# A change to a kernel

A Trainium2 kernel in raw Bass. Each change is traced through the code before it is run; then its result is given, and at the end why.

## The inputs

From the reference program:

~~~python
kernel_name = 'mk_seq_preln_d1_jaxref_r2_7b48f2'
_drawn_inputs = setup_inputs
def setup_inputs(seed: int=0):
    np.random.seed(seed)
    _w = jnp.asarray
    def _L0_attn_setup():
        import jax, jax.numpy as jnp
        import numpy as np
        D_MODEL = 512
        D_STATE = 128
        key = jax.random.key(seed)
        ks = jax.random.split(key, 16)
        dm, ds = (D_MODEL, D_STATE)
        def lin(kw, kb, out_f, in_f):
            bound = 1.0 / np.sqrt(in_f)
            W = jax.random.uniform(kw, (out_f, in_f), jnp.float32, -bound, bound)
            b = jax.random.uniform(kb, (out_f,), jnp.float32, -bound, bound)
            return (W, b)
        x = jax.random.normal(ks[0], (8, 1024, dm), jnp.float32)
        A = jax.random.normal(ks[1], (ds, ds), jnp.float32) * 0.05
        B_w, B_b = lin(ks[2], ks[3], ds, dm)
        C_w, C_b = lin(ks[4], ks[5], dm, ds)
        D_w, D_b = lin(ks[6], ks[7], dm, dm)
        s_w1, s_b1 = lin(ks[8], ks[9], dm // 2, dm)
        s_w2, s_b2 = lin(ks[10], ks[11], ds, dm // 2)
        g_w, g_b = lin(ks[12], ks[13], dm, dm)
        return {'x': x, 'A': A, 'B_w': B_w, 'B_b': B_b, 'C_w': C_w, 'C_b': C_b, 'D_w': D_w, 'D_b': D_b, 's_w1': s_w1, 's_b1': s_b1, 's_w2': s_w2, 's_b2': s_b2, 'g_w': g_w, 'g_b': g_b}
    _L0_attn_in = _L0_attn_setup()
    def _L0_ffn_setup():
        import jax, jax.numpy as jnp
        import numpy as np
        B, S, H, E = (2, 4096, 512, 8)
        SCALE = 0.5
        key = jax.random.key(seed)
        k1, k2 = jax.random.split(key)
        x = jax.random.normal(k1, (B, S, H), dtype=jnp.float32)
        gate_w = jax.random.normal(k2, (E, H), dtype=jnp.float32) * 0.02
        coeff = SCALE * (1.0 + 0.05 * jnp.arange(E, dtype=jnp.float32))
        expert_w = coeff[:, None, None] * jnp.eye(H, dtype=jnp.float32)
        return {'x': x, 'gate_w': gate_w, 'expert_w': expert_w}
    _L0_ffn_in = _L0_ffn_setup()
    _d = {'L0_attn_x': _L0_attn_in['x'], 'L0_attn_A': _L0_attn_in['A'], 'L0_attn_B_w': _L0_attn_in['B_w'], 'L0_attn_B_b': _L0_attn_in['B_b'], 'L0_attn_C_w': _L0_attn_in['C_w'], 'L0_attn_C_b': _L0_attn_in['C_b'], 'L0_attn_D_w': _L0_attn_in['D_w'], 'L0_attn_D_b': _L0_attn_in['D_b'], 'L0_attn_s_w1': _L0_attn_in['s_w1'], 'L0_attn_s_b1': _L0_attn_in['s_b1'], 'L0_attn_s_w2': _L0_attn_in['s_w2'], 'L0_attn_s_b2': _L0_attn_in['s_b2'], 'L0_attn_g_w': _L0_attn_in['g_w'], 'L0_attn_g_b': _L0_attn_in['g_b'], 'L0_ffn_gate_w': _L0_ffn_in['gate_w'], 'L0_ffn_expert_w': _L0_ffn_in['expert_w']}
    _x0 = _d['L0_attn_x']
    _d['L0_attn_x'] = jax.random.normal(jax.random.fold_in(jax.random.key(seed), 1), (2, 4096, 512), dtype=_x0.dtype)
    del _x0
    return _d
def setup_inputs(seed=0):
    import zlib
    import numpy as np
    out = dict(_drawn_inputs(seed))
    spreads = {}
    factors = {'L0_attn_B_b': 8.0,
     'L0_attn_D_b': 4.368,
     'L0_attn_s_w1': 6.165,
     'L0_attn_s_b1': 46.174,
     'L0_attn_s_w2': 6.0,
     'L0_attn_s_b2': 64.0,
     'L0_attn_g_b': 8.0}
    for name, (base, spread) in spreads.items():
        noise = np.random.default_rng([zlib.crc32(name.encode()), seed]).standard_normal(out[name].shape)
        drawn = base * np.exp(spread * noise) if base else spread * noise
        out[name] = jnp.asarray(drawn.astype(out[name].dtype))
    for name, factor in factors.items():
        out[name] = (out[name] * factor).astype(out[name].dtype)
    return out
~~~

## The kernel

This version passes the check below. Parts that the changes do not touch are left out, as marked.

~~~python
import concourse.bass as bass
from concourse import mybir
from contextlib import ExitStack
def preln_ssm_moe_kernel(nc, x, A, B_w, B_b, C_w, C_b, D_w, D_b, s_w1, s_b1, s_w2, s_b2, g_w, g_b,
                         gate_w, expert_w, out):
    f32, f32r, bf16, i32 = mybir.dt.float32, mybir.dt.float32r, mybir.dt.bfloat16, mybir.dt.int32
    ALU, ACT, AX = mybir.AluOpType, mybir.ActivationFunctionType, mybir.AxisListType
    P = 128
    NB, S, D = x.shape
    NS = A.shape[0]
    DH = s_w1.shape[0]
    E = expert_w.shape[0]
    KD, KH = D // P, DH // P
    EPS = 1e-5
    TB = 512
    SB = TB // NB
    NT = TB // P
    NBLK = NB * S // TB
    LASTB = NBLK - 1
    J = 2
    PAIRS = SB // J
    CW = PAIRS * NB
    CH = PAIRS // 2
    CHUNK = 2 * J
    LEVELS = [2 ** i for i in range((CH - 1).bit_length())]
    NSTEP = 3 + len(LEVELS) + 1
    POWERS = [1, J] + [CHUNK * o for o in LEVELS]
    RW = D + 4
    SHIFT, RSTD, TID, GAIN = D, D + 1, D + 2, D + 3
    REG = NB * S + P
    DUMMY = E * REG
    SLOTS = NB * S // P + E - 1
    OOB = NB * S
    RING = 3
    M = 4
    FULL = SLOTS // M
    EARLY = ((NBLK - 2) * TB // P - (E - 1)) // M
    FIRST = EARLY * M
    TABLE = max(FIRST, SLOTS - FIRST)
    SC_RANK, SC_COUNT, SC_TURN = 2 * NT * E, 3 * NT * E, 2 * P
    x_t = [x[n].rearrange("(b t p) d -> b p t d", t=SB // P, p=P) for n in range(NB)]
    out_rows = out.rearrange("n s d -> (n s) d")
    routed = nc.dram_tensor("routed_rows", (DUMMY + P, RW), f32, kind="Internal").ap()
    def wait(eng, sem, value):
        if not isinstance(value, int) or value > 0:
            eng.wait_ge(sem, value)
    with ExitStack() as keep:
        def psum(name):
            return keep.enter_context(nc.psum_tensor(name, [P, 512], f32))
        def sem(name):
            return keep.enter_context(nc.semaphore(name))
        def kb(name, shape, dt=f32):
            return keep.enter_context(nc.sbuf_tensor(name, shape, dt))
        Y = [psum(f"y{i}") for i in range(NT)]
        G, TP, SA, SC = psum("gates"), psum("turned"), psum("scan"), psum("scores")
        XT_BANKS = [SA, TP, SC, G]
        raw = kb("raw_weights", [P, RING, KD, D])
        ident = kb("ident", [P, P])
        tri, ones = kb("strictly_before", [P, P], bf16), kb("ones", [P, P], bf16)
# ... lines 60 to 64 left out
        xrow = [kb(f"x1_rows{q}", [P, NT, RW]) for q in range(2)]
        yb = kb("y_biased", [P, NT, D])
        x2T = kb("x1T_hi", [P, KD, 2 * P], f32r), kb("x1T_lo", [P, KD, 2 * P], f32r)
        scT = kb("scoresT", [2 * E, 2 * P])
        gateT = kb("gateT", [P, KD, 2, E], f32r)
# ... lines 70 to 78 left out
        scores = kb("score_sums", [P, NT, E])
# ... lines 80 to 88 left out
        upto, before, shift = kb("taken_upto", [1, E]), kb("taken_before", [1, E]), kb("taken_shift", [1, E])
# ... lines 90 to 97 left out
        with ExitStack() as main:
            def sb(name, shape, dt=f32):
                return main.enter_context(nc.sbuf_tensor(name, shape, dt))
            def pair(name, shape):
                return sb(name + "_hi", shape, f32r), sb(name + "_lo", shape, f32r)
# ... lines 103 to 105 left out
            AT = pair("A_powers", [P, len(POWERS), NS])
# ... lines 107 to 111 left out
            silu = sb("silu", [P, KH, TB])
            sT = pair("siluT", [P, KH, TB])
            sel = sb("select", [P, TB])
            z = sb("z", [P, J, PAIRS, NB])
            zp = pair("z_half", [P, CW])
            hT = pair("hT", [P, TB])
        with ExitStack() as later:
            We = [later.enter_context(nc.sbuf_tensor("expert" + h, [P, E, KD, D], f32r)) for h in ("_hi", "_lo")]
        first_of, last_of = (z[:, j].rearrange("p c n -> p (c n)") for j in range(J))
        middle, end = (z[:, J - 1].rearrange("p (c a) n -> p a c n", a=2)[:, a] for a in range(2))
        powT, powP = yb[:].rearrange("p t d -> p (t d)"), gate[:].rearrange("p t d -> p (t d)")
        raw_C, raw_A, raw_gate = powT[:, 10 * NS:14 * NS], powT[:, 14 * NS:15 * NS], powP[0:E, 8 * NS:8 * NS + D]
        S_ = {}
        for name in ("bias_loaded cols_loaded A_loaded s1_loaded aux_loaded xin_loaded consts_made consts2_made pad_made ident_made "
                     "bias_sum w_turned w_hi w_lo pow_psum pow_copied pow_hi pow_lo "
                     "gate_stats gate_mean gate_centred stats1 mv1_ready ve1_ready rstd1_ready neg1_ready shift1_ready xn_ready xT_psum xT_hi xT_lo "
                     "s1_psum s1_sig silu_ready silu_hi silu_lo bt_psum s2_psum sel_ready "
                     "scan_psum scan_part scan_sum scan_hi scan_lo down_psum h_sum h_hi h_lo u_ready carry_ready "
                     "g_psum g_sum gate_ready y_psum yb_ready gated x1_ready "
                     "stats2 mv2_ready ve2_ready rstd2_ready negm2_ready shift_ready gain_ready x2T_psum x2T_hi x2T_lo "
                     "scoresT_psum scoresT_ready scores_psum scores_ready top_ready sig_warm hit_ready cand_ready best_ready onehot_ready "
# ... lines 133 to 141 left out
        def counted_waits(eng, *waits):
            waits = [(sem, v if isinstance(v, int) else eng.to_reg(v)) for sem, v in waits]
            eng.wait_ge(S_["ident_made"], 1)
            for sem, v in waits:
                wait(eng, sem, v)
        def by_block(bank):
            return bank[:].rearrange("p (k t) -> p k t", k=KD)
        def token_order(t):
            return t[:].rearrange("p (n c j) -> p j c n", n=NB, j=J)
        JOBS = []
        for k in range(KD):
            JOBS.append(([(raw[:, 0, f, k * P:(k + 1) * P], f * P, P) for f in range(KH)], DH,
# ... lines 154 to 165 left out
        RAW_NEED = [32, 16, 16]
        PREP_BANKS, POW_BANK = Y[:NT - 1], Y[NT - 1]
        JOB_LOAD = ([(S_["s1_loaded"], 16)] * KD + [(raw_loaded[0], RAW_NEED[0])] * 2
# ... lines 169 to 173 left out
        PK = [1] + [2 ** i for i in range(1, POWERS[-1].bit_length() - 1)]
        def tslot(k):
            i = POWERS.index(k)
            return powT[:, i * NS:(i + 1) * NS]
# ... lines 178 to 180 left out
        ROUNDS = [[("T", 1, 0, 0)], [("T", 2, 1, 1), ("P", 2, 1, 1)],
# ... lines 182 to 184 left out
        COPIED = [sum(len(done) for done in ROUNDS[:n]) for n in range(len(ROUNDS) + 1)]
        STAGES = [[("pow", 0), ("pow", 1), ("pow", 2), ("job", 0), ("pow", 3), ("job", 1), ("job", 2), ("pow", 4)]
# ... lines 187 to 190 left out
        EBANKS = [G] + Y
        NE = E * KD
        NEB = len(EBANKS)
        E_STEPS = [9, 12, 16, 18, 21, 28]
        POOL_PIECES = [0, 1, 2, 3, 4, 8, 9, 12, 15, 16, 17, 18, 22, 26]
        def by_pool(n):
            return n in POOL_PIECES
        def pool_count(n):
            return sum(map(by_pool, range(n)))
        def dve_count(n):
            return n - pool_count(n)
        def turn_bank(b, i):
            return SA if b == LASTB and i % 2 else TP
        block = keep.enter_context(nc.Block())
        def load_expert(eng, e):
            eng.dma_start(raw[:, e % RING], expert_w[e].rearrange("(f p) d -> p f d", p=P)
                          ).then_inc(raw_loaded[e % RING], 16)
        @block.sync
        def _(sp):
            def load_x(b):
                wait(sp, S_["xn_ready"], NT * b)
                for n in range(NB):
                    sp.dma_start(xin[:, 2 * n:2 * n + 2, :], x_t[n][b]).then_inc(S_["xin_loaded"], 16)
            def load_residual(b, q, turn):
                wait(sp, rows_sent[q], 16 * NT * turn)
                for n in range(NB):
                    sp.dma_start(xrow[q][:, 2 * n:2 * n + 2, 0:D], x_t[n][b]).then_inc(xres_loaded[q], 16)
# ... lines 218 to 335 left out
            def body(b, q):
                if b > 0:
                    residual(b - 1, 1 - q)
                if b < LASTB:
                    rstd1(b + 1)
                if b >= 2:
                    scatter(b - 2, q)
                if b > 0:
                    rstd2(b - 1, 1 - q)
# ... lines 345 to 347 left out
            def experts(first, end):
                for n in filter(by_pool, range(first, end)):
                    pool.wait_ge(S_["expert_hi"], n + 1)
                    pool.wait_ge(S_["expert_full"], pool_count(n) + 1)
                    hi, lo = We[0][:, n // KD, n % KD, :], We[1][:, n // KD, n % KD, :]
                    nc.gpsimd.tensor_tensor(lo, lo.bitcast(f32), hi.bitcast(f32), ALU.subtract
                                            ).then_inc(S_["expert_lo_pool"], 1)
# ... lines 355 to 384 left out
        def _(act):
# ... lines 386 to 388 left out
            def prep(stage):
                for what, n in STAGES[stage]:
# ... lines 391 to 396 left out
                    else:
                        act.wait_ge(S_["w_turned"], n + 1)
                        nc.scalar.activation(JOBS[n][2][0], job_view(n), ACT.Copy).then_inc(S_["w_hi"], 1)
            def powers_hi():
                act.wait_ge(S_["pow_copied"], COPIED[-1])
                nc.scalar.activation(AT[0][:].rearrange("p k s -> p (k s)"), powT[:, 0:len(POWERS) * NS],
                                     ACT.Copy).then_inc(S_["pow_hi"], 1)
            prep(0)
            act.wait_ge(S_["cols_loaded"], 16 * (KH + 2))
            def tail_hi(b, i):
                act.wait_ge(S_["x2T_psum"], NT * b + i + 1)
                nc.scalar.activation(x2T[0][:, :, i % 2 * P:(i % 2 + 1) * P], by_block(turn_bank(b, i)), ACT.Copy
                                     ).then_inc(S_["x2T_hi"], 1)
            def scoresT(b, pair):
                act.wait_ge(S_["scoresT_psum"], 2 * b + pair + 1)
                nc.scalar.activation(scT[:], SC[0:2 * E, SC_TURN:], ACT.Copy).then_inc(S_["scoresT_ready"], 1)
            def gates(b, i):
                act.wait_ge(S_["g_sum"], NT * b + i + 1)
                nc.scalar.activation(gate[:, i, :], gate[:, i, :], ACT.Sigmoid).then_inc(S_["gate_ready"], 1)
            def normalise1(b, i):
                act.wait_ge(S_["shift1_ready"], b + 1)
                act.wait_ge(S_["xT_psum"], NT * b)
                nc.scalar.activation(xn[:, i, :], xin[:, i, :], ACT.Identity, bias=shift1[:, i:i + 1],
                                     scale=rs1[:, i:i + 1]).then_inc(S_["xn_ready"], 1)
            def body(b):
                tail = b > 0
                ahead = b < LASTB
                for i in range(NT):
                    act.wait_ge(S_["xT_psum"], NT * b + i + 1)
                    nc.scalar.activation(xT[0][:, :, i * P:(i + 1) * P], by_block(XT_BANKS[i]), ACT.Copy
                                         ).then_inc(S_["xT_hi"], 1)
                if not tail:
                    prep(1)
                for m in range(KH):
                    act.wait_ge(S_["s1_psum"], KH * b + m + 1)
                    wait(act, S_["silu_lo"], KH * (b - 1) + m + 1)
                    nc.scalar.activation(silu[:, m, :], (TP, G)[m][:], ACT.Sigmoid, bias=b1[:, m:m + 1]
                                         ).then_inc(S_["s1_sig"], 1)
                    if not tail:
                        prep(2 + m)
                    act.wait_ge(S_["silu_ready"], KH * b + m + 1)
                    nc.scalar.activation(sT[0][:, m, :], silu[:, m, :], ACT.Copy).then_inc(S_["silu_hi"], 1)
                if not tail:
                    prep(2 + KH)
                    powers_hi()
                act.wait_ge(S_["s2_psum"], b + 1)
                nc.scalar.activation(sel[:], SC[:], ACT.Sigmoid, bias=b2[:]).then_inc(S_["sel_ready"], 1)
                if tail:
                    tail_hi(b - 1, 0)
                    tail_hi(b - 1, 1)
                    scoresT(b - 1, 0)
                    tail_hi(b - 1, 2)
                if ahead:
                    normalise1(b + 1, 0)
                gates(b, 0)
                if tail:
                    tail_hi(b - 1, 3)
                if ahead:
                    normalise1(b + 1, 1)
                if tail:
                    scoresT(b - 1, 1)
                if ahead:
                    normalise1(b + 1, 2)
                gates(b, 1)
                if ahead:
                    normalise1(b + 1, 3)
                gates(b, 2)
                act.wait_ge(S_["h_sum"], b + 1)
                nc.scalar.activation(token_order(hT[0]), z[:], ACT.Copy).then_inc(S_["h_hi"], 1)
                gates(b, 3)
            for b in range(NBLK):
                body(b)
            def experts(first, end):
                for n in range(first, end):
                    act.wait_ge(S_["expert_turned"], n + 1)
                    nc.scalar.activation(We[0][:, n // KD, n % KD, :], EBANKS[n % NEB][:], ACT.Copy
                                         ).then_inc(S_["expert_hi"], 1)
# ... lines 474 to 514 left out
        def _(dve):
            def ln1_stats(b, i):
                if i == 0:
                    dve.wait_ge(S_["xin_loaded"], 16 * NB * (b + 1))
                nc.vector.bn_stats(st1[:, i, :], xin[:, i, :]).then_inc(S_["stats1"], 1)
            def ln1_mv(b):
                counted_waits(dve, (S_["stats1"], NT * (b + 1)), (S_["rstd1_ready"], b), (S_["neg1_ready"], b))
                for i in range(NT):
                    ins = nc.vector.bn_aggr(mv1[:, i, :], st1[:, i, :])
                ins.then_inc(S_["mv1_ready"], 1)
# ... lines 525 to 555 left out
            def split(hi, lo, src, n):
                dve.wait_ge(S_["scan_sum"], n)
                nc.vector.tensor_copy(hi, src).then_inc(S_["scan_hi"], 1)
                dve.wait_ge(S_["scan_hi"], n)
                nc.vector.tensor_tensor(lo, src, hi.bitcast(f32), ALU.subtract).then_inc(S_["scan_lo"], 1)
            def add_both(states, b, step, o):
                both = SA[:, 0:2 * (CH - o) * NB].rearrange("p (c h n) -> p h c n", h=2, n=NB)
                dve.wait_ge(S_["scan_psum"], (NSTEP - 1) * b + step)
                nc.vector.tensor_tensor(states, both[:, 0], states, ALU.add).then_inc(S_["scan_part"], 1)
                dve.wait_ge(S_["scan_part"], (NSTEP - 2) * b + step - 1)
                nc.vector.tensor_tensor(states, both[:, 1], states, ALU.add).then_inc(S_["scan_sum"], 1)
            def to_pairs(b):
                n = NSTEP * b + 2
                dve.wait_ge(S_["scan_psum"], (NSTEP - 1) * b + 1)
                nc.vector.tensor_tensor(last_of, SA[:, 0:CW], last_of, ALU.add).then_inc(S_["scan_sum"], 1)
                split(endp[:, :, 0, :], endp[:, :, 1, :], middle, n)
            def to_chunks(b):
                add_both(end, b, 2, 0)
                split(endp[:, :, 0, :], endp[:, :, 1, :], end, NSTEP * b + 3)
            def over(b, l):
                o = LEVELS[l]
                add_both(end[:, o:], b, 3 + l, o)
                split(endp[:, o:, 0, :], endp[:, o:, 1, :], end[:, o:], NSTEP * b + 4 + l)
            def to_middles(b):
                add_both(middle[:, 1:], b, NSTEP - 1, 1)
                split(zp[0][:], zp[1][:], last_of, NSTEP * (b + 1))
            def gate_sum(b, i):
                dve.wait_ge(S_["g_psum"], NT * b + i + 1)
                wait(dve, S_["gated"], NT * (b - 1) + i + 1)
                nc.vector.tensor_tensor(gate[:, i, :], G[:], bias_g[:], ALU.add).then_inc(S_["g_sum"], 1)
            def y_biased(b):
                dve.wait_ge(S_["bias_sum"], 1)
                for i in range(NT):
                    dve.wait_ge(S_["y_psum"], NT * b + i + 1)
                    wait(dve, S_["x1_ready"], NT * (b - 1) + i + 1)
                    nc.vector.tensor_tensor(yb[:, i, :], Y[i][:], bias_y[:], ALU.add).then_inc(S_["yb_ready"], 1)
            def ln2_stats(b, q, i):
                dve.wait_ge(S_["x1_ready"], NT * b + i + 1)
                nc.vector.bn_stats(st2[:, i, :], xrow[q][:, i, 0:D]).then_inc(S_["stats2"], 1)
            def ln2_mv(b):
                counted_waits(dve, (S_["stats2"], NT * (b + 1)), (S_["rstd2_ready"], b), (S_["negm2_ready"], b))
                for i in range(NT):
                    ins = nc.vector.bn_aggr(mv2[:, i, :], st2[:, i, :])
                ins.then_inc(S_["mv2_ready"], 1)
            def tail_lo(b, i):
                dve.wait_ge(S_["x2T_hi"], NT * b + i + 1)
                hi, lo = [h[:, :, i % 2 * P:(i % 2 + 1) * P] for h in x2T]
                nc.vector.tensor_tensor(lo, by_block(turn_bank(b, i)), hi.bitcast(f32), ALU.subtract
                                        ).then_inc(S_["x2T_lo"], 1)
            def choose(b):
                dve.wait_ge(S_["scores_psum"], 2 * b + 2)
                nc.vector.tensor_reduce(scores[:], SC[:, 0:SC_RANK].rearrange("p (t h e) -> p t e h", h=2, e=E),
                                        AX.X, ALU.add).then_inc(S_["scores_ready"], 1)
                dve.wait_ge(S_["scores_ready"], b + 1)
                nc.vector.tensor_reduce(top[:], scores[:], AX.X, ALU.max).then_inc(S_["top_ready"], 1)
                dve.wait_ge(S_["top_ready"], b + 1)
                nc.vector.tensor_tensor(hit[:], scores[:], top[:].unsqueeze(2).to_broadcast([P, NT, E]), ALU.is_ge
                                        ).then_inc(S_["hit_ready"], 1)
                dve.wait_ge(S_["hit_ready"], b + 1)
                nc.vector.scalar_tensor_tensor(cand[:], hit[:], -float(E), e_iota[:], ALU.mult, ALU.add
                                               ).then_inc(S_["cand_ready"], 1)
                dve.wait_ge(S_["cand_ready"], b + 1)
                nc.vector.tensor_reduce(best[:], cand[:], AX.X, ALU.min).then_inc(S_["best_ready"], 1)
                dve.wait_ge(S_["best_ready"], b + 1)
                nc.vector.tensor_tensor(onehot[:, 0:NT, :], cand[:], best[:].unsqueeze(2).to_broadcast([P, NT, E]),
                                        ALU.is_equal).then_inc(S_["onehot_ready"], 1)
# ... lines 622 to 640 left out
            def list_tiles(round_up):
                then(nc.vector.scalar_tensor_tensor(count[:], e_iota[0:1, 0, :], -float(REG), run[0:1, :],
                                                    ALU.mult, ALU.add))
                then(nc.vector.tensor_scalar(tiles_i[:], count[:], float(round_up), None, ALU.add))
                then(nc.vector.tensor_scalar(tiles_s[:], tiles_i[:], P.bit_length() - 1, None, ALU.arith_shift_right))
                then(nc.vector.tensor_copy(tiles_f[:], tiles_s[:]))
                then(nc.vector.tensor_tensor(tiles_f[:], tiles_f[:], taken[:, 0:E], ALU.subtract))
                then(nc.vector.tensor_tensor_scan(cum[:], tiles_f[:], zeros[:], 0.0, ALU.add, ALU.add))
# ... lines 649 to 652 left out
            def slot_experts(first, n):
                wide = [1, n, E]
                then(nc.vector.tensor_tensor(past[:, 0:n], slot_iota[:, 0:n].unsqueeze(2).to_broadcast(wide),
                                             cum[:].unsqueeze(1).to_broadcast(wide), ALU.is_ge))
                then(nc.vector.tensor_reduce(slot_e[:, 0:n], past[:, 0:n], AX.X, ALU.add))
                nc.vector.tensor_scalar(slot_expert[:, first:first + n], slot_e[:, 0:n], float(E - 1), float(D * KD),
                                        ALU.min, ALU.mult).then_inc(S_["expert_table"], 1)
# ... lines 660 to 674 left out
            def silu_lo(b, m):
                dve.wait_ge(S_["silu_hi"], KH * b + m + 1)
                nc.vector.tensor_tensor(sT[1][:, m, :], silu[:, m, :], sT[0][:, m, :].bitcast(f32),
                                        ALU.subtract).then_inc(S_["silu_lo"], 1)
            def silu_product(b, m):
                dve.wait_ge(S_["s1_sig"], KH * b + m + 1)
                nc.vector.scalar_tensor_tensor(silu[:, m, :], (TP, G)[m][:], b1[:, m:m + 1], silu[:, m, :],
                                               ALU.add, ALU.mult).then_inc(S_["silu_ready"], 1)
            def u_in_pairs(b):
                dve.wait_ge(S_["sel_ready"], b + 1)
                dve.wait_ge(S_["bt_psum"], b + 1)
                for n in range(NB):
                    cols = slice(n * SB, (n + 1) * SB)
                    ins = nc.vector.scalar_tensor_tensor(
                        z[:, :, :, n].rearrange("p j c -> p c j"), SA[:, cols].rearrange("p (c j) -> p c j", j=J),
                        bB[:], sel[:, cols].rearrange("p (c j) -> p c j", j=J), ALU.add, ALU.mult)
                if b > 0:
                    ins.then_inc(S_["u_ready"], 1)
                    dve.wait_ge(S_["u_ready"], b)
                    dve.wait_ge(S_["carry_ready"], b)
                    ins = nc.vector.tensor_tensor(z[:, 0, 0, :], z[:, 0, 0, :], carried[:], ALU.add)
                ins.then_inc(S_["scan_sum"], 1)
                split(zp[0][:], zp[1][:], first_of, NSTEP * b + 1)
            def body(b, q, turn):
                tail, ahead = b > 0, b < LASTB
                old, oldq, oldturn = b - 1, 1 - q, turn - (1 - q)
# ... lines 701 to 729 left out
                u_in_pairs(b)
                if tail:
                    tail_lo(old, 0)
                else:
                    ln1_stats(b + 1, 0)
                    ln1_stats(b + 1, 1)
                to_pairs(b)
                if tail:
                    tail_lo(old, 1)
                else:
                    ln1_stats(b + 1, 2)
                    ln1_stats(b + 1, 3)
                    ln1_mv(b + 1)
                to_chunks(b)
                if tail:
                    ln2_stats(old, oldq, 2)
                over(b, 0)
                gate_sum(b, 0)
                over(b, 1)
                if tail:
                    tail_lo(old, 2)
                if not ahead:
                    list_tiles(0)
                over(b, 2)
                if tail:
# ... lines 755 to 764 left out
                    ln2_mv(old)
                if not ahead:
                    slot_experts(0, FIRST)
                gate_sum(b, 2)
                to_middles(b)
                if tail:
                    choose(old)
                dve.wait_ge(S_["down_psum"], b + 1)
                nc.vector.tensor_copy(carried[:], SA[:, CW - NB:CW]).then_inc(S_["carry_ready"], 1)
                nc.vector.tensor_tensor(first_of[:, NB:], SA[:, 0:CW - NB], first_of[:, NB:], ALU.add
                                        ).then_inc(S_["h_sum"], 1)
                if tail:
                    place(old, oldq, oldturn)
                gate_sum(b, 3)
                dve.wait_ge(S_["h_hi"], b + 1)
                nc.vector.tensor_tensor(token_order(hT[1]), z[:], token_order(hT[0]).bitcast(f32), ALU.subtract
                                        ).then_inc(S_["h_lo"], 1)
            dve.wait_ge(S_["cols_loaded"], 16 * (KH + 2))
            dve.wait_ge(S_["consts2_made"], 4)
            for b in range(NBLK):
                body(b, b % 2, b // 2)
            def experts(first, end):
                for n in filter(lambda n: not by_pool(n), range(first, end)):
                    dve.wait_ge(S_["expert_hi"], n + 1)
                    nc.vector.tensor_tensor(We[1][:, n // KD, n % KD, :], EBANKS[n % NEB][:],
                                            We[0][:, n // KD, n % KD, :].bitcast(f32), ALU.subtract
                                            ).then_inc(S_["expert_lo"], 1)
# ... lines 792 to 849 left out
        def _(pe):
            def mm3(dst, left, right, first=True, last=True):
                nc.tensor.matmul(dst, left[0], right[0], start=first, stop=False)
                nc.tensor.matmul(dst, left[0], right[1], start=False, stop=False)
                return nc.tensor.matmul(dst, left[1], right[0], start=False, stop=last)
# ... lines 855 to 879 left out
            def dense(dst, i, w, ks, closed):
                for k in ks:
                    ins = mm3(dst[:], [h[:, k, i * P:(i + 1) * P] for h in xT], [h[:, k, :] for h in w],
                              first=(k == 0), last=closed and k == KD - 1)
                return ins
            def gates(b, i, *ks):
                if 0 in ks and i > 0:
                    pe.wait_ge(S_["g_sum"], NT * b + i)
                ins = dense(G, i, GwT, ks, True)
                if KD - 1 in ks:
                    ins.then_inc(S_["g_psum"], 1)
            def y_dense(b, i, *ks):
                if 0 in ks:
                    wait(pe, S_["yb_ready"], NT * (b - 1) + i + 1)
                dense(Y[i], i, DwT, ks, False)
            def y_state(b):
                pe.wait_ge(S_["h_lo"], b + 1)
                for i in range(NT):
                    mm3(Y[i][:], [h[:, i * P:(i + 1) * P] for h in hT], [h[:] for h in CwT], first=False
                        ).then_inc(S_["y_psum"], 1)
            def tail_turn(b, q, i):
                pe.wait_ge(S_["x1_ready"], NT * b + i + 1)
                bank = turn_bank(b, i)
                if i > 0 and turn_bank(b, i - 1) is bank:
                    pe.wait_ge(S_["x2T_lo"], NT * b + i)
                elif i > 1:
                    pe.wait_ge(S_["x2T_lo"], NT * b + i - 1)
                for k in range(KD):
                    ins = nc.tensor.transpose(bank[:, k * P:(k + 1) * P], xrow[q][:, i, k * P:(k + 1) * P], ident[:])
                ins.then_inc(S_["x2T_psum"], 1)
            def tail_scores(b, pair):
                pe.wait_ge(S_["x2T_lo"], NT * b + 2 * pair + 2)
                hi, lo = x2T
                for k in range(KD):
                    if k == KD - 1:
                        for kl in range(KD):
                            nc.tensor.matmul(SC[0:E, SC_TURN:], gateT[:, kl, 0, :], lo[:, kl, :], start=False, stop=False)
                    ins = nc.tensor.matmul(SC[0:2 * E, SC_TURN:], gateT[:, k].rearrange("p h e -> p (h e)"), hi[:, k, :],
                                           start=(k == 0), stop=(k == KD - 1))
                ins.then_inc(S_["scoresT_psum"], 1)
            def tail_back(b, pair):
                counted_waits(pe, (S_["scoresT_ready"], 2 * b + pair + 1))
                for i in range(2):
                    at = (2 * pair + i) * 2 * E
                    ins = nc.tensor.transpose(SC[:, at:at + 2 * E], scT[:, i * P:(i + 1) * P], ident[0:2 * E, 0:2 * E])
                ins.then_inc(S_["scores_psum"], 1)
            def tail_ranks(b):
                pe.wait_ge(S_["onehot_ready"], b + 1)
                nc.tensor.matmul(SC[:, SC_RANK:SC_COUNT + E], tri[:], onehot[:].rearrange("p t e -> p (t e)"),
                                 start=True, stop=False)
                for i in range(1, NT + 1):
                    ins = nc.tensor.matmul(SC[:, SC_RANK + i * E:SC_COUNT + E], ones[:],
                                           onehot[:, 0:NT + 1 - i, :].rearrange("p t e -> p (t e)"),
                                           start=False, stop=(i == NT))
                ins.then_inc(S_["rank_psum"], 1)
            def power(k):
                return [h[:, POWERS.index(k), :] for h in AT]
            def pairs(b, step, counted):
                pe.wait_ge(S_["scan_lo"], NSTEP * b + step)
                mm3(SA[:, 0:CW], power(1), [h[:] for h in zp]).then_inc(counted, 1)
# ... lines 940 to 945 left out
            def to_pairs(b):
                pairs(b, 1, S_["scan_psum"])
            def to_chunks(b):
                chunks(b, 2, J, 0)
            def over(b, l):
                chunks(b, 3 + l, CHUNK * LEVELS[l], LEVELS[l])
            def to_middles(b):
                chunks(b, NSTEP - 1, J, 1)
            def down(b):
                pairs(b, NSTEP, S_["down_psum"])
            def body(b, q):
                tail = b > 0
                free = ((S_["h_sum"], b), (S_["x2T_lo"], NT * (b - 1)), (S_["run_ready"], b - 1), (S_["g_sum"], NT * b))
                for i in range(NT):
                    pe.wait_ge(S_["xn_ready"], NT * b + i + 1)
                    wait(pe, *free[i])
                    for k in range(KD):
                        ins = nc.tensor.transpose(XT_BANKS[i][:, k * P:(k + 1) * P],
# ... lines 964 to 996 left out
                              first=(m == 0), last=(m == KH - 1))
                ins.then_inc(S_["s2_psum"], 1)
                y_dense(b, 0, 2, 3)
                y_dense(b, 1, 0, 1)
                if tail:
                    tail_turn(b - 1, 1 - q, 0)
                y_dense(b, 1, 2)
                if b == 0:
                    pe.wait_ge(S_["pow_lo"], 1)
                to_pairs(b)
                y_dense(b, 1, 3)
                gates(b, 0, 0)
                if tail:
                    tail_turn(b - 1, 1 - q, 1)
                gates(b, 0, 1)
                to_chunks(b)
                gates(b, 0, 2, 3)
                if tail:
                    tail_scores(b - 1, 0)
                over(b, 0)
                y_dense(b, 2, 0, 1)
                if tail:
                    tail_turn(b - 1, 1 - q, 2)
                    tail_back(b - 1, 0)
                over(b, 1)
                y_dense(b, 2, 2, 3)
                if tail:
                    tail_turn(b - 1, 1 - q, 3)
                gates(b, 1, 0)
                over(b, 2)
                gates(b, 1, 1, 2, 3)
                over(b, 3)
                y_dense(b, 3, 0, 1)
                if tail:
                    tail_scores(b - 1, 1)
                over(b, 4)
                y_dense(b, 3, 2)
                gates(b, 2, 0)
                if tail:
                    tail_back(b - 1, 1)
                over(b, 5)
                gates(b, 2, 1, 2, 3)
                to_middles(b)
                y_dense(b, 3, 3)
                gates(b, 3, 0)
                down(b)
                gates(b, 3, 1)
                if tail:
                    tail_ranks(b - 1)
                gates(b, 3, 2, 3)
            for b in range(NBLK):
                body(b, b % 2)
            def experts(first, end):
                for n in range(first, end):
                    e, k = n // KD, n % KD
                    pe.wait_ge(raw_loaded[e % RING], RAW_NEED[e % RING] + 16 * (e // RING + 1))
                    if n < NEB:
                        pe.wait_ge(*((S_["g_sum"], NT * NBLK), (S_["yb_ready"], NT * LASTB + n))[min(n, 1)])
                    elif n == NEB:
                        pe.wait_ge(S_["yb_ready"], NT * NBLK)
                    if n >= NEB and by_pool(n - NEB):
                        pe.wait_ge(S_["expert_full"], pool_count(n - NEB) + 1)
# ... lines 1059 to 1121 left out
_INS = ["x", "A", "B_w", "B_b", "C_w", "C_b", "D_w", "D_b", "s_w1", "s_b1", "s_w2", "s_b2", "g_w", "g_b"]
_NAMES = ["L0_attn_" + n for n in _INS] + ["L0_ffn_gate_w", "L0_ffn_expert_w"]
def kernel(**inputs):
# ... lines 1125 to 1129 left out
    for name in _NAMES:
        a = np.ascontiguousarray(inputs[name])
        arrays[name] = a
        args.append(nc.dram_tensor(name, a.shape, mybir.dt.from_np(a.dtype), kind="ExternalInput").ap())
    shape = arrays["L0_attn_x"].shape
    args.append(nc.dram_tensor("out", shape, mybir.dt.float32, kind="ExternalOutput").ap())
# ... lines 1136 to 1139 left out
~~~

## The check

Each version is built for the chip and then run in the instruction-level simulator with its race detector on. The run must end, and the outputs must be finite and agree with the reference within bounds. A version can fail by a data race, a semaphore race, a deadlock, NaN or inf, wrong values, a read of memory that it has not written, or a refusal by the build. The simulator fills memory that was never written with NaN and refuses most reads of bytes that still belong to an earlier tile.

## Change 1, to the kernel above

~~~diff
--- before.py
+++ after.py
@@ -53,7 +53,7 @@
             return keep.enter_context(nc.sbuf_tensor(name, shape, dt))
         Y = [psum(f"y{i}") for i in range(NT)]
         G, TP, SA, SC = psum("gates"), psum("turned"), psum("scan"), psum("scores")
-        XT_BANKS = [SA, TP, SC, G]
+        XT_BANKS = [SA, TP, G, SC]
         raw = kb("raw_weights", [P, RING, KD, D])
         ident = kb("ident", [P, P])
         tri, ones = kb("strictly_before", [P, P], bf16), kb("ones", [P, P], bf16)
@@ -112,13 +112,14 @@
             silu = sb("silu", [P, KH, TB])
             sT = pair("siluT", [P, KH, TB])
             sel = sb("select", [P, TB])
-            z = sb("z", [P, J, PAIRS, NB])
+            z = sb("z", [P, PAIRS, J, NB])
             zp = pair("z_half", [P, CW])
-            hT = pair("hT", [P, TB])
+            hT = pair("hT", [P, PAIRS, J, NB])
+            x2T_late = pair("x1T_late", [P, KD, 2 * P])
         with ExitStack() as later:
             We = [later.enter_context(nc.sbuf_tensor("expert" + h, [P, E, KD, D], f32r)) for h in ("_hi", "_lo")]
-        first_of, last_of = (z[:, j].rearrange("p c n -> p (c n)") for j in range(J))
-        middle, end = (z[:, J - 1].rearrange("p (c a) n -> p a c n", a=2)[:, a] for a in range(2))
+        first_of, last_of = (z[:, :, j, :] for j in range(J))
+        middle, end = (last_of.rearrange("p (c a) n -> p a c n", a=2)[:, a] for a in range(2))
         powT, powP = yb[:].rearrange("p t d -> p (t d)"), gate[:].rearrange("p t d -> p (t d)")
         raw_C, raw_A, raw_gate = powT[:, 10 * NS:14 * NS], powT[:, 14 * NS:15 * NS], powP[0:E, 8 * NS:8 * NS + D]
         S_ = {}
@@ -126,7 +127,7 @@
                      "bias_sum w_turned w_hi w_lo pow_psum pow_copied pow_hi pow_lo "
                      "gate_stats gate_mean gate_centred stats1 mv1_ready ve1_ready rstd1_ready neg1_ready shift1_ready xn_ready xT_psum xT_hi xT_lo "
                      "s1_psum s1_sig silu_ready silu_hi silu_lo bt_psum s2_psum sel_ready "
-                     "scan_psum scan_part scan_sum scan_hi scan_lo down_psum h_sum h_hi h_lo u_ready carry_ready "
+                     "scan_psum scan_part scan_sum scan_hi scan_lo down_psum h_sum h_last h_hi h_lo u_ready carry_ready "
                      "g_psum g_sum gate_ready y_psum yb_ready gated x1_ready "
                      "stats2 mv2_ready ve2_ready rstd2_ready negm2_ready shift_ready gain_ready x2T_psum x2T_hi x2T_lo "
                      "scoresT_psum scoresT_ready scores_psum scores_ready top_ready sig_warm hit_ready cand_ready best_ready onehot_ready "
@@ -146,8 +147,13 @@
                 wait(eng, sem, v)
         def by_block(bank):
             return bank[:].rearrange("p (k t) -> p k t", k=KD)
-        def token_order(t):
-            return t[:].rearrange("p (n c j) -> p j c n", n=NB, j=J)
+        def state_tile(h, i):
+            per = SB // P
+            return h[:].rearrange("p c j n -> p n (c j)")[:, i // per, i % per * P:(i % per + 1) * P]
+        def in_pairs(t, cols=CW):
+            return t[:, 0:cols].rearrange("p (c n) -> p c n", n=NB)
+        def turned_rows(b, i):
+            return x2T if b == LASTB or i < NT // 2 else x2T_late
         JOBS = []
         for k in range(KD):
             JOBS.append(([(raw[:, 0, f, k * P:(k + 1) * P], f * P, P) for f in range(KH)], DH,
@@ -200,7 +206,7 @@
         def dve_count(n):
             return n - pool_count(n)
         def turn_bank(b, i):
-            return SA if b == LASTB and i % 2 else TP
+            return (TP, SA if b == LASTB else Y[NT - 1])[i % 2]
         block = keep.enter_context(nc.Block())
         def load_expert(eng, e):
             eng.dma_start(raw[:, e % RING], expert_w[e].rearrange("(f p) d -> p f d", p=P)
@@ -405,7 +411,7 @@
             act.wait_ge(S_["cols_loaded"], 16 * (KH + 2))
             def tail_hi(b, i):
                 act.wait_ge(S_["x2T_psum"], NT * b + i + 1)
-                nc.scalar.activation(x2T[0][:, :, i % 2 * P:(i % 2 + 1) * P], by_block(turn_bank(b, i)), ACT.Copy
+                nc.scalar.activation(turned_rows(b, i)[0][:, :, i % 2 * P:(i % 2 + 1) * P], by_block(turn_bank(b, i)), ACT.Copy
                                      ).then_inc(S_["x2T_hi"], 1)
             def scoresT(b, pair):
                 act.wait_ge(S_["scoresT_psum"], 2 * b + pair + 1)
@@ -444,25 +450,29 @@
                 if tail:
                     tail_hi(b - 1, 0)
                     tail_hi(b - 1, 1)
-                    scoresT(b - 1, 0)
-                    tail_hi(b - 1, 2)
                 if ahead:
                     normalise1(b + 1, 0)
-                gates(b, 0)
-                if tail:
+                if tail:
+                    tail_hi(b - 1, 2)
                     tail_hi(b - 1, 3)
+                    scoresT(b - 1, 0)
                 if ahead:
                     normalise1(b + 1, 1)
-                if tail:
-                    scoresT(b - 1, 1)
+                gates(b, 0)
                 if ahead:
                     normalise1(b + 1, 2)
+                if tail:
+                    scoresT(b - 1, 1)
                 gates(b, 1)
                 if ahead:
                     normalise1(b + 1, 3)
+                act.wait_ge(S_["scan_lo"], NSTEP * (b + 1))
+                for half, h in zip(zp, hT):
+                    ins = nc.scalar.activation(h[:, :, J - 1, :], in_pairs(half), ACT.Copy)
+                ins.then_inc(S_["h_last"], 1)
                 gates(b, 2)
                 act.wait_ge(S_["h_sum"], b + 1)
-                nc.scalar.activation(token_order(hT[0]), z[:], ACT.Copy).then_inc(S_["h_hi"], 1)
+                nc.scalar.activation(hT[0][:, :, 0, :], first_of, ACT.Copy).then_inc(S_["h_hi"], 1)
                 gates(b, 3)
             for b in range(NBLK):
                 body(b)
@@ -567,7 +577,7 @@
             def to_pairs(b):
                 n = NSTEP * b + 2
                 dve.wait_ge(S_["scan_psum"], (NSTEP - 1) * b + 1)
-                nc.vector.tensor_tensor(last_of, SA[:, 0:CW], last_of, ALU.add).then_inc(S_["scan_sum"], 1)
+                nc.vector.tensor_tensor(last_of, in_pairs(SA, CW), last_of, ALU.add).then_inc(S_["scan_sum"], 1)
                 split(endp[:, :, 0, :], endp[:, :, 1, :], middle, n)
             def to_chunks(b):
                 add_both(end, b, 2, 0)
@@ -578,7 +588,7 @@
                 split(endp[:, o:, 0, :], endp[:, o:, 1, :], end[:, o:], NSTEP * b + 4 + l)
             def to_middles(b):
                 add_both(middle[:, 1:], b, NSTEP - 1, 1)
-                split(zp[0][:], zp[1][:], last_of, NSTEP * (b + 1))
+                split(in_pairs(zp[0]), in_pairs(zp[1]), last_of, NSTEP * (b + 1))
             def gate_sum(b, i):
                 dve.wait_ge(S_["g_psum"], NT * b + i + 1)
                 wait(dve, S_["gated"], NT * (b - 1) + i + 1)
@@ -599,7 +609,7 @@
                 ins.then_inc(S_["mv2_ready"], 1)
             def tail_lo(b, i):
                 dve.wait_ge(S_["x2T_hi"], NT * b + i + 1)
-                hi, lo = [h[:, :, i % 2 * P:(i % 2 + 1) * P] for h in x2T]
+                hi, lo = [h[:, :, i % 2 * P:(i % 2 + 1) * P] for h in turned_rows(b, i)]
                 nc.vector.tensor_tensor(lo, by_block(turn_bank(b, i)), hi.bitcast(f32), ALU.subtract
                                         ).then_inc(S_["x2T_lo"], 1)
             def choose(b):
@@ -686,7 +696,7 @@
                 for n in range(NB):
                     cols = slice(n * SB, (n + 1) * SB)
                     ins = nc.vector.scalar_tensor_tensor(
-                        z[:, :, :, n].rearrange("p j c -> p c j"), SA[:, cols].rearrange("p (c j) -> p c j", j=J),
+                        z[:, :, :, n], SA[:, cols].rearrange("p (c j) -> p c j", j=J),
                         bB[:], sel[:, cols].rearrange("p (c j) -> p c j", j=J), ALU.add, ALU.mult)
                 if b > 0:
                     ins.then_inc(S_["u_ready"], 1)
@@ -694,7 +704,7 @@
                     dve.wait_ge(S_["carry_ready"], b)
                     ins = nc.vector.tensor_tensor(z[:, 0, 0, :], z[:, 0, 0, :], carried[:], ALU.add)
                 ins.then_inc(S_["scan_sum"], 1)
-                split(zp[0][:], zp[1][:], first_of, NSTEP * b + 1)
+                split(in_pairs(zp[0]), in_pairs(zp[1]), first_of, NSTEP * b + 1)
             def body(b, q, turn):
                 tail, ahead = b > 0, b < LASTB
                 old, oldq, oldturn = b - 1, 1 - q, turn - (1 - q)
@@ -730,24 +740,23 @@
                 u_in_pairs(b)
                 if tail:
                     tail_lo(old, 0)
+                    tail_lo(old, 1)
                 else:
                     ln1_stats(b + 1, 0)
                     ln1_stats(b + 1, 1)
                 to_pairs(b)
                 if tail:
-                    tail_lo(old, 1)
+                    ln2_stats(old, oldq, 2)
                 else:
                     ln1_stats(b + 1, 2)
                     ln1_stats(b + 1, 3)
                     ln1_mv(b + 1)
                 to_chunks(b)
-                if tail:
-                    ln2_stats(old, oldq, 2)
                 over(b, 0)
+                if tail:
+                    tail_lo(old, 2)
+                over(b, 1)
                 gate_sum(b, 0)
-                over(b, 1)
-                if tail:
-                    tail_lo(old, 2)
                 if not ahead:
                     list_tiles(0)
                 over(b, 2)
@@ -765,20 +774,20 @@
                     ln2_mv(old)
                 if not ahead:
                     slot_experts(0, FIRST)
+                to_middles(b)
                 gate_sum(b, 2)
-                to_middles(b)
-                if tail:
-                    choose(old)
                 dve.wait_ge(S_["down_psum"], b + 1)
                 nc.vector.tensor_copy(carried[:], SA[:, CW - NB:CW]).then_inc(S_["carry_ready"], 1)
-                nc.vector.tensor_tensor(first_of[:, NB:], SA[:, 0:CW - NB], first_of[:, NB:], ALU.add
+                nc.vector.tensor_tensor(first_of[:, 1:], in_pairs(SA, CW - NB), first_of[:, 1:], ALU.add
                                         ).then_inc(S_["h_sum"], 1)
+                if tail:
+                    choose(old)
+                dve.wait_ge(S_["h_hi"], b + 1)
+                nc.vector.tensor_tensor(hT[1][:, :, 0, :], first_of, hT[0][:, :, 0, :].bitcast(f32), ALU.subtract
+                                        ).then_inc(S_["h_lo"], 1)
                 if tail:
                     place(old, oldq, oldturn)
                 gate_sum(b, 3)
-                dve.wait_ge(S_["h_hi"], b + 1)
-                nc.vector.tensor_tensor(token_order(hT[1]), z[:], token_order(hT[0]).bitcast(f32), ALU.subtract
-                                        ).then_inc(S_["h_lo"], 1)
             dve.wait_ge(S_["cols_loaded"], 16 * (KH + 2))
             dve.wait_ge(S_["consts2_made"], 4)
             for b in range(NBLK):
@@ -891,32 +900,43 @@
             def y_dense(b, i, *ks):
                 if 0 in ks:
                     wait(pe, S_["yb_ready"], NT * (b - 1) + i + 1)
+                    if i == NT - 1:
+                        wait(pe, S_["x2T_lo"], NT * b)
                 dense(Y[i], i, DwT, ks, False)
             def y_state(b):
+                pe.wait_ge(S_["h_last"], b + 1)
                 pe.wait_ge(S_["h_lo"], b + 1)
                 for i in range(NT):
-                    mm3(Y[i][:], [h[:, i * P:(i + 1) * P] for h in hT], [h[:] for h in CwT], first=False
+                    mm3(Y[i][:], [state_tile(h, i) for h in hT], [h[:] for h in CwT], first=False
                         ).then_inc(S_["y_psum"], 1)
-            def tail_turn(b, q, i):
+            def tail_turn(b, q, i, between=None):
                 pe.wait_ge(S_["x1_ready"], NT * b + i + 1)
-                bank = turn_bank(b, i)
-                if i > 0 and turn_bank(b, i - 1) is bank:
-                    pe.wait_ge(S_["x2T_lo"], NT * b + i)
+                if i == 1 and b < LASTB:
+                    pe.wait_ge(S_["yb_ready"], NT * (b + 1))
                 elif i > 1:
                     pe.wait_ge(S_["x2T_lo"], NT * b + i - 1)
                 for k in range(KD):
-                    ins = nc.tensor.transpose(bank[:, k * P:(k + 1) * P], xrow[q][:, i, k * P:(k + 1) * P], ident[:])
-                ins.then_inc(S_["x2T_psum"], 1)
+                    ins = nc.tensor.transpose(turn_bank(b, i)[:, k * P:(k + 1) * P], xrow[q][:, i, k * P:(k + 1) * P], ident[:])
+                    if k == KD - 1:
+                        ins.then_inc(S_["x2T_psum"], 1)
+                    if between:
+                        score_product(b, 0, (i - NT // 2) * KD + k)
+            SCORE_ORDER = [(0, k) for k in range(KD - 1)] + [(1, k) for k in range(KD)] + [(0, KD - 1)]
+            def score_product(b, pair, n):
+                a, k = SCORE_ORDER[n]
+                if n == 0:
+                    pe.wait_ge(S_["x2T_lo"], NT * b + 2 * pair + 2)
+                part = turned_rows(b, 2 * pair)[a][:, k, :]
+                if a:
+                    nc.tensor.matmul(SC[0:E, SC_TURN:], gateT[:, k, 0, :], part, start=False, stop=False)
+                else:
+                    ins = nc.tensor.matmul(SC[0:2 * E, SC_TURN:], gateT[:, k].rearrange("p h e -> p (h e)"), part,
+                                           start=(n == 0), stop=(k == KD - 1))
+                    if k == KD - 1:
+                        ins.then_inc(S_["scoresT_psum"], 1)
             def tail_scores(b, pair):
-                pe.wait_ge(S_["x2T_lo"], NT * b + 2 * pair + 2)
-                hi, lo = x2T
-                for k in range(KD):
-                    if k == KD - 1:
-                        for kl in range(KD):
-                            nc.tensor.matmul(SC[0:E, SC_TURN:], gateT[:, kl, 0, :], lo[:, kl, :], start=False, stop=False)
-                    ins = nc.tensor.matmul(SC[0:2 * E, SC_TURN:], gateT[:, k].rearrange("p h e -> p (h e)"), hi[:, k, :],
-                                           start=(k == 0), stop=(k == KD - 1))
-                ins.then_inc(S_["scoresT_psum"], 1)
+                for n in range(2 * KD):
+                    score_product(b, pair, n)
             def tail_back(b, pair):
                 counted_waits(pe, (S_["scoresT_ready"], 2 * b + pair + 1))
                 for i in range(2):
@@ -955,7 +975,7 @@
                 pairs(b, NSTEP, S_["down_psum"])
             def body(b, q):
                 tail = b > 0
-                free = ((S_["h_sum"], b), (S_["x2T_lo"], NT * (b - 1)), (S_["run_ready"], b - 1), (S_["g_sum"], NT * b))
+                free = ((S_["h_sum"], b), (S_["x2T_lo"], NT * (b - 1)), (S_["g_sum"], NT * b), (S_["run_ready"], b - 1))
                 for i in range(NT):
                     pe.wait_ge(S_["xn_ready"], NT * b + i + 1)
                     wait(pe, *free[i])
@@ -997,53 +1017,49 @@
                               first=(m == 0), last=(m == KH - 1))
                 ins.then_inc(S_["s2_psum"], 1)
                 y_dense(b, 0, 2, 3)
+                if tail:
+                    tail_turn(b - 1, 1 - q, 0)
+                    tail_turn(b - 1, 1 - q, 1)
                 y_dense(b, 1, 0, 1)
-                if tail:
-                    tail_turn(b - 1, 1 - q, 0)
-                y_dense(b, 1, 2)
                 if b == 0:
                     pe.wait_ge(S_["pow_lo"], 1)
                 to_pairs(b)
-                y_dense(b, 1, 3)
+                y_dense(b, 1, 2, 3)
                 gates(b, 0, 0)
-                if tail:
-                    tail_turn(b - 1, 1 - q, 1)
-                gates(b, 0, 1)
                 to_chunks(b)
-                gates(b, 0, 2, 3)
-                if tail:
-                    tail_scores(b - 1, 0)
+                if tail:
+                    tail_turn(b - 1, 1 - q, 2, True)
+                gates(b, 0, 1, 2)
                 over(b, 0)
-                y_dense(b, 2, 0, 1)
-                if tail:
-                    tail_turn(b - 1, 1 - q, 2)
+                if tail:
+                    tail_turn(b - 1, 1 - q, 3, True)
+                gates(b, 0, 3)
+                y_dense(b, 2, 0)
+                over(b, 1)
+                y_dense(b, 2, 1, 2, 3)
+                over(b, 2)
+                gates(b, 1, 0, 1)
+                if tail:
                     tail_back(b - 1, 0)
-                over(b, 1)
-                y_dense(b, 2, 2, 3)
-                if tail:
-                    tail_turn(b - 1, 1 - q, 3)
-                gates(b, 1, 0)
-                over(b, 2)
-                gates(b, 1, 1, 2, 3)
+                gates(b, 1, 2)
                 over(b, 3)
-                y_dense(b, 3, 0, 1)
+                gates(b, 1, 3)
                 if tail:
                     tail_scores(b - 1, 1)
                 over(b, 4)
-                y_dense(b, 3, 2)
-                gates(b, 2, 0)
+                y_dense(b, 3, 0, 1)
                 if tail:
                     tail_back(b - 1, 1)
                 over(b, 5)
-                gates(b, 2, 1, 2, 3)
+                gates(b, 2, 0, 1, 2)
                 to_middles(b)
-                y_dense(b, 3, 3)
-                gates(b, 3, 0)
+                gates(b, 2, 3)
+                y_dense(b, 3, 2, 3)
                 down(b)
-                gates(b, 3, 1)
+                gates(b, 3, 0, 1, 2)
                 if tail:
                     tail_ranks(b - 1)
-                gates(b, 3, 2, 3)
+                gates(b, 3, 3)
             for b in range(NBLK):
                 body(b, b % 2)
             def experts(first, end):
~~~

### Trace

**1. Hunks in order.**
- `XT_BANKS` becomes [SA, TP, G, SC].
- `z` goes to [P, PAIRS, J, NB] and `hT` to the same shape. New pair `x2T_late` [P, 4, 256]. `first_of`, `last_of` become strided views, and `middle`, `end` are now taken from `last_of`.
- New semaphore `h_last`.
- `token_order` goes; `state_tile`, `in_pairs`, `turned_rows` come.
- `turn_bank`: odd tiles use Y[3] before LASTB, SA at LASTB.
- ACT: `tail_hi` target; body reordered; two copies of `zp` into `hT`; `h_hi` covers only j=0.
- DVE: operand shapes in `to_pairs`, `to_middles`, `u_in_pairs`; `tail_lo`; body reordered.
- PE: extra wait in `y_dense`; `y_state`; `tail_turn` with interleaved `score_product`; `free` swapped; body reordered.

Constants: NB=2, SB=256, PAIRS=128, CW=256, CH=64, six LEVELS, NSTEP=10, NT=KD=4, SC_TURN=256.

**2. Bank swap.** Does each bank still have its own guard? Tile 2 now writes G behind `(S_["g_sum"], NT * b)`, so all four gate sums of b-1 have read G. Tile 3 writes SC behind `run_ready` b-1; the ranks of block b-2 were consumed in body b-1. The swap in `free` matches the swap in banks. The first-layer product into G needs all 512 token columns of xT, though its wait lines are left out.

**3. Layouts.** `z[:, :, j, :]` is [P,128,2] with steps 4 and 1. `last_of.rearrange("p (c a) n -> p a c n", a=2)` splits c into 64×2, so `end` is still [P,64,2]. The carry line `z[:, 0, 0, :]` names c=0, j=0 in both layouts. `in_pairs(SA, CW - NB)` is [P,127,2], matching `first_of[:, 1:]`. In `u_in_pairs`, `z[:, :, :, n]` is [P,128,2], matching (c j). In `state_tile`, c has step 4 and j step 2, so (c j) merges to 256 entries of step 2; tile i=3 gives n=1, columns 128..255. The old token order n·256+c·2+j gives the same tokens. The stationary operand then steps two f32r elements along the partition; dim 0 still steps one row, and 8-byte steps keep element alignment. Shapes agree.

**4. The last half of hT.** Is `last_of` final when ACT copies `zp`? Splits per block: u, pairs, chunks, six overs, middles: 10. `scan_lo` ≥ 10(b+1) is the middles split, after `middle[:, 1:]` was added. `down` only changes `first_of`. So `zp` holds the hi and lo of the final `last_of`; copying f32r to f32r keeps them.

Who overwrites `zp` next? DVE in `u_in_pairs(b+1)`. DVE waits `h_hi` b+1 in body b, and that instruction follows the two copies on ACT, a strict FIFO queue. There is also the `h_last` wait in PE's `y_state`, whose `y_psum` DVE awaits in `y_biased`. The second chain closes it through semaphores; its call line is left out, but tail work in body b+1 needs yb.

Does ACT overwrite `hT` under `y_state`? The next copies wait `scan_lo` 10(b+2), which depends on PE's scan products of body b+1; the call of `y_state` is left out, so its exact place is unseen. The old full write of `hT` followed the same scan, later by one step.

DVE writes hT[1] at j=0 and ACT at j=1: disjoint elements, and DVE waits `h_hi` anyway. PE waits both `h_last` and `h_lo`.

**5. Y[3] as turn bank.** Body b=1: `tail_turn(0, …, 1)` waits `yb_ready` ≥ 4, so DVE has read all Y banks of block 0. Tile 3 waits `x2T_lo` ≥ 0+2, so tile 1 has left Y[3]. `y_dense(1,3,0)` waits `yb_ready` 4 and `x2T_lo` 4, so tile 3 has left as well. At b=0 that second value is 0 and `wait` skips it. At LASTB the old expression gave no wait at i=1 and `NT * b + i - 1` for i=2, 3; the new branches give the same. TP for tile 2 waits `x2T_lo` ≥ 1, tile 0.

**6. x2T and x2T_late.** ACT now writes tiles 2 and 3 before `scoresT` 0. For b-1 < LASTB those land in `x2T_late`, so pair 0 in `x2T` is untouched. Next body's tile 0 overwrites `x2T` after ACT passed `scoresT` of both pairs. At LASTB all use `x2T`, as before. Growth is 8 KiB in `main`, which shares space with the 128 KiB of `We`; the total cannot be formed. The `We` writes follow `expert_turned`, behind the last score products on PE that read `x2T_late`.

**7. Score order.** n runs 0..3 in tile 2, 4..7 in tile 3. Order: hi 0,1,2, lo 0..3, hi 3. `start` only at n=0, `stop` and increment at n=7. Between them PE writes TP, Y[3], SA, G, never SC. The Trainium skill's page on PSUM states that `first_mm` clears only the bank it writes, so the transposes leave this group alone. SC was read by `sel`; n=0 waits `x2T_lo`, reached after DVE passed `sel_ready`. `tail_back` waits `scoresT_ready`; `scT` is rewritten after pair 1, which PE issues after `tail_back` 0.

**8. Deadlock, body b≥1.** Run by hand:
- PE turns 0 and 1 precede `to_pairs`; ACT evacuates both after `sel`; DVE does lo 0 and 1 after u. These close.
- DVE lo 2 follows over 0; PE turn 2 precedes over 0.
- ACT puts `normalise1(b+1, 0)` before `tail_hi` 2. Could shift1 of b+1 need a DVE line after lo 2? The tail branch's `ln1` lines are left out. At b=0 they stand before `to_chunks`; Pool's `rstd1(b + 1)` precedes `scatter` and `rstd2`. No printed line makes a cycle, though this remains an unseen place.
- PE turn 3 needs only lo 1. `scoresT` 0 then follows.
- PE `gates(b,1,0)` waits gate sum 0, which DVE does after over 1; PE issued over 1 and over 2 first.
- `gates(b,1,3)` comes after PE over 3, which needs only DVE's over 2 split, so either place of DVE's hidden `gate_sum(b, 1)` works.
- Pair 1 needs lo 3; as before it sits between PE over 3 and 4.
- PE `gates(b,2,3)` follows `to_middles`; DVE's `gate_sum(b, 2)` follows its own `to_middles`. PE `down` needs the middles split; `gates(b,3,0)` needs gate sum 2.
- DVE: `h_sum`, `choose`, then `h_hi`. ACT reaches `h_hi` after `gates` 2, already summed. `place` needs ranks, which PE issues after `onehot`; gate sum 3 needs `gates(b,3,3)`, next on PE.
All printed links close.

**9. Moved DVE reads.** `choose` now reads SC after `down_psum`; the next SC write is `tail_ranks`, behind `onehot_ready`. `ln2_stats(…, 2)` carries its own `x1_ready` wait, and Pool's residual is first in its body.

**10. Weighing.** No certain fault was found. The riskiest new access is the transpose into Y[3], closed by `wait(pe, S_["x2T_lo"], NT * b)` and the `yb_ready` wait. Residual doubts are the hidden `ln1` position against `normalise1` (a hang) and the space for `x2T_late`. The forecast is that the version passes.

Verdict before the run: it passes the check (chance of passing: 82 in 100).

### Result

The version passed the check. It also gave the right result on a Trainium2 chip.

## Why change 1 passed

A near version failed with a data race:

~~~text
PsumBankConflict: PSUM bank conflict (core 0): PE WRITE(scores) and the earlier Activation READ(scores) both use PSUM bank 7, partitions 0-31, and nothing orders them: the earlier instruction is Activation instruction #68 and engine PE is only synchronized with Activation instructions through #67.
Prior Instruction I-1971 : ACT Activation wait:S[scoresT_psum]>=1 out=[dt.float32@scoresT_set:[[256, 16], [1, 256]]] in=[dt.float32@scores_set+256:[[512, 16], [1, 256]], 0, 1, 0] func=ActivationFunctionType.Copy  update:S[scoresT_ready]++1
[cut]
~~~

From that version to this one:

~~~diff
--- before.py
+++ after.py
@@ -1039,10 +1039,12 @@
                 y_dense(b, 2, 1, 2, 3)
                 over(b, 2)
-                gates(b, 1, 0, 1, 2)
+                gates(b, 1, 0, 1)
+                if tail:
+                    tail_back(b - 1, 0)
+                gates(b, 1, 2)
                 over(b, 3)
                 gates(b, 1, 3)
                 if tail:
                     tail_scores(b - 1, 1)
-                    tail_back(b - 1, 0)
                 over(b, 4)
                 y_dense(b, 3, 0, 1)
~~~

The fragile place is bank SC. `scoresT` on ACT reads `SC[0:2 * E, SC_TURN:]` for pair 0, and `tail_scores(b - 1, 1)` on PE then writes the same columns. The write's own guard, `pe.wait_ge(S_["x2T_lo"], NT * b + 2 * pair + 2)`, is no help: it goes back through DVE to ACT's `tail_hi` of tile 3, and ACT now issues `scoresT(b - 1, 0)` after that. The order comes from `tail_back(b - 1, 0)`, whose `counted_waits(pe, (S_["scoresT_ready"], 2 * b + pair + 1))` makes PE wait for that ACT read. Here it is issued between `gates(b, 1, 0, 1)` and `gates(b, 1, 2)`, before pair 1's products.

The near version called `tail_back(b - 1, 0)` only after `tail_scores(b - 1, 1)`. Its message fits: PE's write to bank 7 conflicts with an earlier ACT read waiting on `scoresT_psum`, while PE is synchronized with ACT only through #67, one short of #68. That #67 is the tile 3 copy is likely; the message does not name it.

The deciding rule is in the message, that nothing orders the two uses of one bank and partitions. The Trainium skill's PSUM page says such a pair raises a collision error on the chip when the two accesses overlap in time; no run of the near version on a chip is shown.

The trace in hindsight. The pass was reached without testing the riskiest pair. Step 7 notes that pair 1 comes "after `tail_back` 0", but uses it for `scT`; pair 1's write to SC against ACT's read of SC is never tested, and step 10 names Y[3] as the riskiest place.

Step 4, "`down` only changes `first_of`": `down` writes SA, from which DVE fills `carried` as well as `first_of`.

Step 8, "PE turn 3 needs only lo 1": it also waits `x1_ready` ≥ NT * (b - 1) + 4, which is NT * b.

Step 8's hidden `ln1` position and `gate_sum(b, 1)`, its over 3 claim (`chunks`) and step 6's space were left-out lines; the pass settles the hang and space doubts for this version.

To carry over. When PE score products are reordered around a transpose that carries the wait on ACT's read of the same PSUM bank, check that this wait still precedes the next write to the bank. A wait on an earlier ACT instruction does not cover a later one.
